# A change to a kernel

A Trainium2 kernel in Tile for eight cores. Each change is traced through the code before it is run; then its result is given, and at the end why.

## The inputs

From the reference program:

~~~python
kernel_name = 'mk_adj_resnorm_d2_adj_r2_1bdeec'
~~~

The reference program's inputs, by name, type and shape, before any split over the cores:

~~~text
x: bfloat16 [32, 256, 128]
adj: bfloat16 [32, 256, 256]
L0_gnn_w_se: bfloat16 [3, 128]
L0_gnn_b_se: bfloat16 [3]
L0_gnn_conv1_w: bfloat16 [128, 128, 1]
L0_gnn_bn1_g: bfloat16 [128]
L0_gnn_bn1_b: bfloat16 [128]
L0_gnn_bn1_m: bfloat16 [128]
L0_gnn_bn1_v: bfloat16 [128]
L0_gnn_conv2_w: bfloat16 [128, 128, 17]
L0_gnn_bn2_g: bfloat16 [128]
L0_gnn_bn2_b: bfloat16 [128]
L0_gnn_bn2_m: bfloat16 [128]
L0_gnn_bn2_v: bfloat16 [128]
L0_gnn_w_msg: bfloat16 [128, 128]
L0_gnn_b_msg: bfloat16 [128]
L0_gnn_w_ih: bfloat16 [384, 256]
L0_gnn_b_ih: bfloat16 [384]
L0_gnn_w_hh: bfloat16 [384, 128]
L0_gnn_b_hh: bfloat16 [384]
L1_gnn_eps: bfloat16 [1]
L1_gnn_W1: bfloat16 [128, 256]
L1_gnn_b1: bfloat16 [256]
L1_gnn_W2: bfloat16 [256, 128]
L1_gnn_b2: bfloat16 [128]
~~~

## The kernel

This version passes the check below.

~~~python
import numpy as np
import concourse.bass as bass
import concourse.tile as tile
from concourse import mybir
from concourse.libnrt import PhysicalAddress
from concourse.replica_groups import get_dma_mask_from_physical, logical_to_physical_core_id
BF = mybir.dt.bfloat16
F32 = mybir.dt.float32
AF = mybir.ActivationFunctionType
OP = mybir.AluOpType
EPS = 1e-5
NB = 4
P = 128
NT = 9
def input_shard_spec():
    eight = ("core_a", "core_b", "hbm")
    return {"x": (eight, None, None), "adj": (eight, None, None)}
def _dist_masks():
    m = np.zeros((P, 8), np.float32)
    for p in range(P):
        t = (p % 32) // 3
        if t == 0:
            m[p, 0], m[p, 4] = 1, 2
        elif t == 1:
            m[p, 1], m[p, 7] = 1, -1
        elif t == 2:
            m[p, 2], m[p, 7] = 1, -1
        elif t == 3:
            m[p, 3], m[p, 5] = 1, -1
        elif t == 4:
            m[p, 3], m[p, 6] = 1, -1
    return m
def kernel(tc: tile.TileContext, ins: dict, outs: list) -> None:
    nc = tc.nc
    pe, act, dve, pool, sp = nc.tensor, nc.scalar, nc.vector, nc.gpsimd, nc.sync
    out = outs[0][:]
    ins = {k: v[:] for k, v in ins.items()}
    with (
        tc.sbuf_pool(name="sb", bufs=1) as sb,
        tc.sbuf_pool(name="wk", bufs=2) as wk,
        tc.psum_pool(name="ps", bufs=8) as ps,
    ):
        def bank(dt=F32, cols=None):
            return ps.tile([P, cols or (512 if dt == F32 else 1024)], dt, name="bank", tag="bank")
        x_nat = sb.tile([P, NB, 2, P], BF, name="x_nat")
        adj_nat = sb.tile([P, NB, 2, 256], BF, name="adj_nat")
        c2_nat = sb.tile([P, P, 17], BF, name="c2_nat")
        c1_nat = sb.tile([P, P], BF, name="c1_nat")
        wmsg_nat = sb.tile([P, P], BF, name="wmsg_nat")
        wih_nat = sb.tile([P, 3, 256], BF, name="wih_nat")
        whh_nat = sb.tile([P, 3, P], BF, name="whh_nat")
        w1 = sb.tile([P, 256], BF, name="w1")
        w2 = sb.tile([P, 2, P], BF, name="w2")
        wse_nat = sb.tile([3, P], BF, name="wse_nat")
        vec_a = sb.tile([8, P], BF, name="vec_a")
        vec_b = sb.tile([8, P], BF, name="vec_b")
        bmsg = sb.tile([1, P], BF, name="bmsg")
        b2_bc = sb.tile([P, P], BF, name="b2_bc")
        eps_bc = sb.tile([P, 1], BF, name="eps_bc")
        masks = sb.tile([P, 8], F32, name="masks")
        masks_dram = nc.inline_tensor(_dist_masks(), name="dist_masks")
        xv = ins["x"].rearrange("b (p j) d -> p b j d", j=2)
        av = ins["adj"].rearrange("b (p j) m -> p b j m", j=2)
        sp.dma_start(out=x_nat[:, 0:2], in_=xv[:, 0:2])
        act.dma_start(out=c1_nat[:], in_=ins["L0_gnn_conv1_w"].rearrange("o i k -> o (i k)"))
        sp.dma_start(out=x_nat[:, 2:4], in_=xv[:, 2:4])
        act.dma_start(out=c2_nat[:], in_=ins["L0_gnn_conv2_w"])
        for i, n in enumerate(("bn1_g", "bn1_b", "bn1_m", "bn1_v", "bn2_g", "bn2_b", "bn2_m", "bn2_v")):
            (sp if i % 2 else pool).dma_start(out=vec_a[i : i + 1, :], in_=ins["L0_gnn_" + n].unsqueeze(0))
        sp.dma_start(out=wse_nat[:], in_=ins["L0_gnn_w_se"])
        sp.dma_start(out=wmsg_nat[:], in_=ins["L0_gnn_w_msg"])
        sp.dma_start(out=bmsg[:], in_=ins["L0_gnn_b_msg"].unsqueeze(0))
        sp.dma_start(out=masks[:], in_=masks_dram[:, :])
        sp.dma_start(out=adj_nat[:, 0:2], in_=av[:, 0:2])
        sp.dma_start(out=adj_nat[:, 2:4], in_=av[:, 2:4])
        sp.dma_start(out=wih_nat[:], in_=ins["L0_gnn_w_ih"].rearrange("(g p) c -> p g c", p=P))
        sp.dma_start(out=whh_nat[:], in_=ins["L0_gnn_w_hh"].rearrange("(g p) c -> p g c", p=P))
        pool.dma_start(out=vec_b[0:3, :], in_=ins["L0_gnn_b_ih"].rearrange("(g p) -> g p", p=P))
        pool.dma_start(out=vec_b[3:6, :], in_=ins["L0_gnn_b_hh"].rearrange("(g p) -> g p", p=P))
        pool.dma_start(out=vec_b[6:8, :], in_=ins["L1_gnn_b1"].rearrange("(g p) -> g p", p=P))
        pool.dma_start(out=eps_bc[:], in_=ins["L1_gnn_eps"].unsqueeze(0).partition_broadcast(P))
        sp.dma_start(out=w1[:], in_=ins["L1_gnn_W1"])
        sp.dma_start(out=w2[:], in_=ins["L1_gnn_W2"].rearrange("(k p) d -> p k d", p=P))
        pool.dma_start(out=b2_bc[:], in_=ins["L1_gnn_b2"].unsqueeze(0).partition_broadcast(P))
        ident_f = sb.tile([P, P], F32, name="ident_f")
        ident = sb.tile([P, P], BF, name="ident")
        ones = sb.tile([1, P], BF, name="ones")
        dve.memset(ident_f[:], 0.0)
        pool.affine_select(
            out=ident_f[:], in_=ident_f[:], compare_op=OP.not_equal, fill=1.0, base=0,
            pattern=[[-1, P]], channel_multiplier=1,
        )
        dve.tensor_copy(ident[:], ident_f[:])
        dve.memset(ones[:], 1.0)
        mhalf = sb.tile([P, 8], F32, name="mhalf")
        dve.memset(mhalf[:], -0.5)
        hpad = sb.tile([P, 3, NB, 136], BF, name="hpad")
        pool.memset(hpad[:], 0.0)
        wse_rep = sb.tile([P, 32], BF, name="wse_rep")
        pool.memset(wse_rep[:], 0.0)
        every = sb.tile([P, NB, 8, 256], BF, name="every")
        pool.memset(every[:], 0.0)
        xT = sb.tile([P, NB, 2, P], BF, name="xT")
        for h in range(2):
            t = bank(BF)
            for k in range(4):
                b, j = 2 * h + k // 2, k % 2
                pe.transpose(t[:, k * P : (k + 1) * P], x_nat[:, b, j, :], ident[:])
            act.copy(xT[:, 2 * h : 2 * h + 2].rearrange("p b j n -> p (b j n)"), t[:, 0:512])
        c1T = sb.tile([P, P], BF, name="c1T")
        wmsgT = sb.tile([P, P], BF, name="wmsgT")
        t = bank(BF)
        pe.transpose(t[:, 0:P], c1_nat[:], ident[:])
        pe.transpose(t[:, P : 2 * P], wmsg_nat[:], ident[:])
        pe.transpose(t[:, 2 * P : 2 * P + 3], wse_nat[:], ident[0:3, 0:3])
        dve.tensor_copy(c1T[:], t[:, 0:P])
        dve.tensor_copy(wmsgT[:], t[:, P : 2 * P])
        dve.tensor_copy(
            wse_rep[:, 0:15].rearrange("p (r c) -> p r c", c=3),
            t[:, 2 * P : 2 * P + 3].unsqueeze(1).to_broadcast([P, 5, 3]),
        )
        bn = sb.tile([P, 2, 4], F32, name="bn")
        t = bank(BF)
        pe.transpose(t[:, 0:8], vec_a[:], ident[0:8, 0:8])
        dve.tensor_copy(bn[:].rearrange("p a b -> p (a b)"), t[:, 0:8])
        bns = sb.tile([P, 2, 1], F32, name="bns")
        bnt = sb.tile([P, 2, 1], F32, name="bnt")
        dve.tensor_scalar(bns[:], bn[:, :, 3:4], EPS, None, op0=OP.add)
        pool.tensor_tensor(bns[:, :, 0], bns[:, :, 0], mhalf[:, 0:2], op=OP.pow)
        dve.tensor_tensor(bns[:], bns[:], bn[:, :, 0:1], op=OP.mult)
        dve.tensor_tensor(bnt[:], bn[:, :, 2:3], bns[:], op=OP.mult)
        dve.tensor_tensor(bnt[:], bn[:, :, 1:2], bnt[:], op=OP.subtract)
        for h in range(2):
            t = bank()
            pe.matmul(t[:], c1T[:], xT[:, 2 * h : 2 * h + 2].rearrange("p b j n -> p (b j n)"), start=True, stop=True)
            tv = t[:].rearrange("p (b j n) -> p j b n", b=2, j=2)
            act.activation(
                hpad[:, 0:2, 2 * h : 2 * h + 2, 4:132], tv, AF.Relu, bias=bnt[:, 0, :], scale=bns[:, 0, :]
            )
            pool.tensor_tensor(
                hpad[:, 2, 2 * h : 2 * h + 2, 4:132], hpad[:, 0, 2 * h : 2 * h + 2, 4:132],
                hpad[:, 1, 2 * h : 2 * h + 2, 4:132], op=OP.add,
            )
        s_ps = bank()
        for b in range(NB):
            pe.matmul(
                s_ps[32 * b : 32 * b + 32, 0:256], wse_rep[:], xT[:, b].rearrange("p j n -> p (j n)"),
                start=True, stop=True,
            )
        sh = sb.tile([P, 256], BF, name="sh")
        q = sb.tile([P, 256], F32, name="q")
        qhi = sb.tile([P, 256], BF, name="qhi")
        qlo = sb.tile([P, 256], BF, name="qlo")
        tl = sb.tile([P, 256], F32, name="tl")
        tr = sb.tile([P, 256], F32, name="tr")
        L = sb.tile([P, 256], BF, name="L")
        R = sb.tile([P, 256], BF, name="R")
        dve.tensor_copy(sh[:], s_ps[:, 0:256])
        dve.tensor_tensor(q[:], sh[:], sh[:], op=OP.mult)
        dve.tensor_copy(qhi[:], q[:])
        dve.tensor_tensor(qlo[:], q[:], qhi[:], op=OP.subtract)
        mk = lambda i: masks[:, i : i + 1]
        pool.tensor_scalar(tl[:], sh[:], mk(0), mk(3), op0=OP.mult, op1=OP.add)
        pool.tensor_scalar(tr[:], sh[:], mk(4), mk(7), op0=OP.mult, op1=OP.add)
        dve.scalar_tensor_tensor(tl[:], qhi[:], mk(1), tl[:], op0=OP.mult, op1=OP.add)
        dve.scalar_tensor_tensor(L[:], qlo[:], mk(2), tl[:], op0=OP.mult, op1=OP.add)
        dve.scalar_tensor_tensor(tr[:], qhi[:], mk(5), tr[:], op0=OP.mult, op1=OP.add)
        dve.scalar_tensor_tensor(R[:], qlo[:], mk(6), tr[:], op0=OP.mult, op1=OP.add)
        A = sb.tile([P, NB, 2, 256], BF, name="A")
        for b in range(NB):
            t = bank()
            rows = slice(32 * b, 32 * b + 32)
            for i in range(2):
                pe.matmul(
                    t[:, 256 * i : 256 * i + 256], L[rows, i * P : (i + 1) * P], R[rows, :], start=True, stop=True,
                    tile_position=(32 * b, 0),
                )
            act.activation(A[:, b].rearrange("p i n -> p (i n)"), t[:], AF.Exp)
        adjT = sb.tile([P, NB, 2, 256], BF, name="adjT")
        AM = sb.tile([P, NB, 2, 256], BF, name="AM")
        for h in range(2):
            t = bank(BF)
            for bb in range(2):
                b = 2 * h + bb
                for i in range(2):
                    for j in range(2):
                        pe.transpose(
                            t[:, bb * 512 + i * 256 + j * P :][:, 0:P],
                            adj_nat[:, b, j, :].rearrange("p (q i) -> p i q", i=2)[:, i, :], ident[:],
                        )
            dve.tensor_copy(adjT[:, 2 * h : 2 * h + 2].rearrange("p b i n -> p (b i n)"), t[:])
            for bb in range(2):
                b = 2 * h + bb
                dve.tensor_tensor(AM[:, b], A[:, b], adjT[:, b], op=OP.mult)
        diag = sb.tile([P, P], BF, name="diag")
        e1 = sb.tile([P, 1], F32, name="e1")
        dve.tensor_scalar(e1[:], eps_bc[:], 1.0, None, op0=OP.add)
        dve.tensor_scalar(diag[:], ident_f[:], e1[:], None, op0=OP.mult)
        for b in range(NB):
            for i in range(2):
                blk = adjT[:, b, i, i * P : (i + 1) * P]
                pool.tensor_tensor(blk, blk, diag[:], op=OP.add)
        msg = sb.tile([P, NB, 2, P], BF, name="msg")
        xnmp = sb.tile([P, NB, 256], BF, name="xnmp")
        for h in range(2):
            t = bank()
            pe.matmul(
                t[:], ones[:], bmsg[:].unsqueeze(1).to_broadcast([1, 4, P]), start=True, stop=False,
            )
            for k in range(4):
                b, i = 2 * h + k // 2, k % 2
                pe.matmul(t[:, k * P : (k + 1) * P], xT[:, b, i, :], wmsgT[:], start=False, stop=k == 3)
            act.activation(msg[:, 2 * h : 2 * h + 2].rearrange("p b i e -> p (b i e)"), t[:], AF.Relu)
        E = sb.tile([P, NT, P], BF, name="E")
        D0 = sb.tile([P, NT, P], BF, name="D0")
        D1 = sb.tile([P, NT, P], BF, name="D1")
        O = sb.tile([P, 8, P], BF, name="O")
        for taps, dst in (((0, 2, 4, 6), E[:, 0:4]), ((8, 10, 12, 14, 16), E[:, 4:9]),
                          ((1, 3, 5, 7), O[:, 0:4]), ((9, 11, 13, 15), O[:, 4:8])):
            t = bank(BF)
            for n, k in enumerate(taps):
                pe.transpose(t[:, n * P : (n + 1) * P], c2_nat[:, :, k], ident[:])
            act.copy(dst.rearrange("p k o -> p (k o)"), t[:, 0 : len(taps) * P])
        dve.tensor_tensor(D0[:, 0:8], O[:], E[:, 0:8], op=OP.subtract)
        dve.tensor_scalar(D0[:, 8:9], E[:, 8:9], -1.0, None, op0=OP.mult)
        dve.tensor_tensor(D1[:, 1:9], O[:], E[:, 1:9], op=OP.subtract)
        dve.tensor_scalar(D1[:, 0:1], E[:, 0:1], -1.0, None, op0=OP.mult)
        wihT = sb.tile([P, 2, 3, P], BF, name="wihT")
        whhT = sb.tile([P, 3, P], BF, name="whhT")
        t = bank(BF)
        for c in range(2):
            for g in range(3):
                pe.transpose(t[:, (c * 3 + g) * P :][:, 0:P], wih_nat[:, g, c * P : (c + 1) * P], ident[:])
        act.copy(wihT[:].rearrange("p c g o -> p (c g o)"), t[:, 0 : 6 * P])
        t = bank(BF)
        for g in range(3):
            pe.transpose(t[:, g * P : (g + 1) * P], whh_nat[:, g, :], ident[:])
        pe.transpose(t[:, 3 * P : 3 * P + 8], vec_b[:], ident[0:8, 0:8])
        dve.tensor_copy(whhT[:].rearrange("p g o -> p (g o)"), t[:, 0 : 3 * P])
        vb = sb.tile([P, 8], F32, name="vb")
        dve.tensor_copy(vb[:], t[:, 3 * P : 3 * P + 8])
        brz = sb.tile([P, 2], F32, name="brz")
        dve.tensor_tensor(brz[:], vb[:, 0:2], vb[:, 3:5], op=OP.add)
        dve.tensor_scalar(brz[:, 1:2], brz[:, 1:2], -1.0, None, op0=OP.mult)
        for h in range(2):
            t = bank()
            for bb in range(2):
                b = 2 * h + bb
                for i in range(2):
                    pe.matmul(
                        t[:, bb * 256 : bb * 256 + 256], msg[:, b, i, :], AM[:, b, i, :], start=i == 0, stop=i == 1
                    )
            dve.tensor_copy(xnmp[:, 2 * h : 2 * h + 2].rearrange("p b n -> p (b n)"), t[:])
        x2 = sb.tile([P, NB, 256], BF, name="x2")
        pool.tensor_scalar(x2[:], xT[:].rearrange("p b j n -> p b (j n)"), 2.0, 0.0, op0=OP.mult, op1=OP.add)
        outt = sb.tile([P, NB, 2, P], BF, name="outt")
        def layer_norm(srcs, dsts, nblk):
            st = wk.tile([P, nblk, 6], F32, name="st")
            mv = wk.tile([P, nblk, 2], F32, name="mv")
            rs = wk.tile([P, nblk], F32, name="rs")
            for k in range(nblk):
                dve.bn_stats(st[:, k, :], srcs(k))
                dve.bn_aggr(mv[:, k, :], st[:, k, :])
            dve.tensor_scalar(rs[:], mv[:, :, 1], EPS, None, op0=OP.add)
            pool.tensor_tensor(rs[:], rs[:], mhalf[:, 0:nblk], op=OP.pow)
            for k in range(nblk):
                dve.tensor_scalar(
                    dsts(k), srcs(k), mv[:, k, 0:1], rs[:, k : k + 1], op0=OP.subtract, op1=OP.mult
                )
        def gather(cc, every, outt, b):
            for arm in tc.SwitchCoreId([mybir.EngineType.Pool], n=128):
                r = arm.logical % 8
                first = arm.logical - r
                phys = [logical_to_physical_core_id(first + k) for k in range(8)]
                masks_in = [get_dma_mask_from_physical(p, phys[0]) for p in phys[1:]]
                root = PhysicalAddress.from_phys(phys[0])
                if r:
                    cc.remote_dma(
                        every[:, b, r, :], outt[:, b].rearrange("p j d -> p (j d)"), remote_sem=cc.sems[b],
                        pid=root.pnc, routing_id=root.rid, dma_engine_mask=masks_in[r - 1],
                    )
                else:
                    cc.wait_entry_barrier(synchronizes=[every[:, b]])
                    cc.wait_inc(cc.sems[b], sum(m.bit_count() for m in masks_in), acquire=[every[:, b]])
        with tc.collective(replica_groups=[list(range(8))], shared_outs=[every[:]], sems=NB) as cc:
            for h in range(2):
                bs = slice(2 * h, 2 * h + 2)
                flat = lambda a: a.rearrange("p b n -> p (b n)")
                m = bank()
                q0 = bank()
                for k in range(NT):
                    pe.matmul(m[:, 0:256], E[:, k, :], hpad[:, 2, bs, k : k + P], start=k == 0, stop=k == NT - 1)
                tm = wk.tile([P, 2, P], BF, name="tm")
                act.activation(
                    tm[:].rearrange("p b n -> p (b n)"), m[:, 0:256], AF.Identity, bias=bnt[:, 1, :], scale=bns[:, 1, :]
                )
                for j, D, src in ((0, D0, 1), (1, D1, 0)):
                    for k in range(NT):
                        pe.matmul(
                            q0[:, j * 256 : j * 256 + 256], D[:, k, :], hpad[:, src, bs, k : k + P],
                            start=k == 0, stop=k == NT - 1,
                        )
                u = wk.tile([P, 2, 2, P], BF, name="u")
                for b in range(2):
                    dve.tensor_tensor(
                        u[:, b], tm[:, b].unsqueeze(1).to_broadcast([P, 2, P]), xT[:, 2 * h + b], op=OP.add
                    )
                y = wk.tile([P, 2, 256], BF, name="y")
                qv = q0[:].rearrange("p (j b n) -> p b j n", j=2, b=2)
                for b in range(2):
                    dve.scalar_tensor_tensor(
                        y[:, b].rearrange("p (j n) -> p j n", j=2), qv[:, b], bns[:, 1, :], u[:, b],
                        op0=OP.mult, op1=OP.add,
                    )
                xc = wk.tile([P, 2, 256], BF, name="xc")
                dve.tensor_scalar(xc[:], y[:], 0.0, None, op0=OP.max)
                xTh = xT[:, bs].rearrange("p b j n -> p (b j n)")
                xnh = flat(xnmp[:, bs])
                xch = flat(xc[:])
                gh = bank()
                pe.matmul(gh[:], whhT[:, 2, :], xTh, start=True, stop=True)
                gr, gz, gn = bank(), bank(), bank()
                for g, t in ((0, gr), (1, gz)):
                    pe.matmul(t[:], whhT[:, g, :], xTh, start=True, stop=False)
                    pe.matmul(t[:], wihT[:, 1, g, :], xnh, start=False, stop=False)
                    pe.matmul(t[:], wihT[:, 0, g, :], xch, start=False, stop=True)
                pe.matmul(gn[:], wihT[:, 1, 2, :], xnh, start=True, stop=False)
                pe.matmul(gn[:], wihT[:, 0, 2, :], xch, start=False, stop=True)
                r = wk.tile([P, 512], BF, name="r")
                zc = wk.tile([P, 512], BF, name="zc")
                act.activation(r[:], gr[:], AF.Sigmoid, bias=brz[:, 0:1])
                act.activation(zc[:], gz[:], AF.Sigmoid, bias=brz[:, 1:2], scale=-1.0)
                un = wk.tile([P, 512], F32, name="un")
                dve.scalar_tensor_tensor(un[:], gh[:], vb[:, 5:6], r[:], op0=OP.add, op1=OP.mult)
                dve.tensor_tensor(un[:], gn[:], un[:], op=OP.add)
                nn = wk.tile([P, 512], BF, name="nn")
                act.activation(nn[:], un[:], AF.Tanh, bias=vb[:, 2:3])
                w = wk.tile([P, 512], BF, name="w")
                dve.tensor_tensor(w[:], xTh, nn[:], op=OP.subtract)
                dve.tensor_tensor(w[:], w[:], zc[:], op=OP.mult)
                v = wk.tile([P, 512], BF, name="v")
                dve.tensor_tensor(v[:], flat(x2[:, bs]), w[:], op=OP.subtract)
                t = bank(BF)
                for k in range(4):
                    pe.transpose(t[:, k * P : (k + 1) * P], v[:, k * P : (k + 1) * P], ident[:])
                x1 = wk.tile([P, 2, 2, P], BF, name="x1")
                layer_norm(
                    lambda k: t[:, k * P : (k + 1) * P], lambda k: x1[:, k // 2, k % 2, :], 4
                )
                x1b = wk.tile([P, 2, 2, P], F32, name="x1b")
                for k in range(4):
                    pool.tensor_tensor(x1b[:, k // 2, k % 2, :], x1[:, k // 2, k % 2, :], b2_bc[:], op=OP.add)
                ag = bank()
                for b in range(2):
                    for i in range(2):
                        pe.matmul(
                            ag[:, b * 256 : b * 256 + 256], x1[:, b, i, :], adjT[:, 2 * h + b, i, :],
                            start=i == 0, stop=i == 1,
                        )
                hT = wk.tile([P, 512], BF, name="hT")
                dve.tensor_copy(hT[:], ag[:])
                h1 = wk.tile([P, 2, 512], BF, name="h1")
                for k in range(2):
                    t1 = bank()
                    pe.matmul(t1[:], w1[:, k * P : (k + 1) * P], hT[:], start=True, stop=True)
                    if k == 0:
                        act.activation(h1[:, k, :], t1[:], AF.Relu, bias=vb[:, 6:7])
                    else:
                        dve.tensor_scalar(h1[:, k, :], t1[:], vb[:, 7:8], 0.0, op0=OP.add, op1=OP.max)
                o = bank()
                for n in range(4):
                    for k in range(2):
                        pe.matmul(
                            o[:, n * P : (n + 1) * P], h1[:, k, n * P : (n + 1) * P], w2[:, k, :],
                            start=k == 0, stop=k == 1,
                        )
                y2 = wk.tile([P, 4, P], F32, name="y2")
                dve.tensor_tensor(
                    y2[:].rearrange("p n d -> p (n d)"), o[:], x1b[:].rearrange("p b j d -> p (b j d)"), op=OP.add
                )
                layer_norm(lambda k: y2[:, k, :], lambda k: outt[:, 2 * h + k // 2, k % 2, :], 4)
                for b in (2 * h, 2 * h + 1):
                    gather(cc, every, outt, b)
            ov = out.rearrange("(r b) (p j) d -> b p r (j d)", b=NB, j=2)
            for b in range(NB):
                sp.dma_start(out=ov[b][:, 0, :], in_=outt[:, b].rearrange("p j d -> p (j d)"))
                sp.dma_start(out=ov[b][:, 1:8, :], in_=every[:, b, 1:8, :])
~~~

## The check

Each version is built for the chip and then run in the instruction-level simulator with its race detector on. The run must end, and the outputs must be finite and agree with the reference within bounds. A version can fail by a data race, a semaphore race, a deadlock, NaN or inf, wrong values, a read of memory that it has not written, or a refusal by the build. The simulator fills memory that was never written with NaN and refuses most reads of bytes that still belong to an earlier tile. Tile gives a tile its slot at its first write; tiles of one tag take their slots in the order in which the code first writes them, while other ready work may be reordered; a deadlock over slots is found when the kernel is built. The race detector takes semaphore waits and drains, with what follows from them, as order. Queue order serves between TensorE's matmuls and transposes, except in the row-tile case below; on another engine it does not order a compute instruction's write after an earlier compute instruction's read, whatever the distance. It also counts as data races, when nothing orders them, two engines on one PSUM bank and 32-partition quadrant, reads included; two matmuls from different row tiles of one tiling mode into one bank and quadrant; and two Pool instructions in which different Q7 cores both read or both write the same 16 partitions, the cores being counted from each operand's start partition. A wait on an engine's compute instruction covers its earlier compute instructions. Most reads of SBUF or PSUM bytes last written under another tensor's name are refused, padding included.

## Change 1, to the kernel above

~~~diff
--- before.py
+++ after.py
@@ -30,6 +30,8 @@
         elif t == 4:
             m[p, 3], m[p, 6] = 1, -1
     return m
+def _centering():
+    return (np.eye(P) - 1.0 / P).astype(np.float32)
 def kernel(tc: tile.TileContext, ins: dict, outs: list) -> None:
     nc = tc.nc
     pe, act, dve, pool, sp = nc.tensor, nc.scalar, nc.vector, nc.gpsimd, nc.sync
@@ -37,11 +39,34 @@
     ins = {k: v[:] for k, v in ins.items()}
     with (
         tc.sbuf_pool(name="sb", bufs=1) as sb,
-        tc.sbuf_pool(name="wk", bufs=2) as wk,
+        tc.sbuf_pool(name="wk", bufs=4) as wk,
         tc.psum_pool(name="ps", bufs=8) as ps,
     ):
-        def bank(dt=F32, cols=None):
-            return ps.tile([P, cols or (512 if dt == F32 else 1024)], dt, name="bank", tag="bank")
+        def bank(dt=F32):
+            return ps.tile([P, 512 if dt == F32 else 1024], dt, name="bank", tag="bank")
+        zeros = sb.tile([P, 512], BF, name="zeros")
+        dve.memset(zeros[:], 0.0)
+        ident_f = sb.tile([P, P], F32, name="ident_f")
+        ident = sb.tile([P, P], BF, name="ident")
+        pool.memset(ident_f[:], 0.0)
+        pool.affine_select(
+            out=ident_f[:], in_=ident_f[:], compare_op=OP.not_equal, fill=1.0, base=0,
+            pattern=[[-1, P]], channel_multiplier=1,
+        )
+        dve.tensor_copy(ident[:], ident_f[:])
+        cent2 = sb.tile([P, P], BF, name="cent2")
+        centm = sb.tile([P, P], BF, name="centm")
+        dve.tensor_scalar(cent2[:], ident_f[:], 2.0, -2.0 / P, op0=OP.mult, op1=OP.add)
+        dve.tensor_scalar(centm[:], ident_f[:], -1.0, 1.0 / P, op0=OP.mult, op1=OP.add)
+        ones = sb.tile([1, P], BF, name="ones")
+        dve.memset(ones[:], 1.0)
+        mhalf = sb.tile([P, 8], F32, name="mhalf")
+        dve.memset(mhalf[:], -0.5)
+        hpad = sb.tile([P, 3, NB, 136], BF, name="hpad")
+        dve.memset(hpad[:, :, :, 0:4], 0.0)
+        dve.memset(hpad[:, :, :, 132:136], 0.0)
+        wse_rep = sb.tile([P, 32], BF, name="wse_rep")
+        dve.memset(wse_rep[:], 0.0)
         x_nat = sb.tile([P, NB, 2, P], BF, name="x_nat")
         adj_nat = sb.tile([P, NB, 2, 256], BF, name="adj_nat")
         c2_nat = sb.tile([P, P, 17], BF, name="c2_nat")
@@ -52,25 +77,28 @@
         w1 = sb.tile([P, 256], BF, name="w1")
         w2 = sb.tile([P, 2, P], BF, name="w2")
         wse_nat = sb.tile([3, P], BF, name="wse_nat")
-        vec_a = sb.tile([8, P], BF, name="vec_a")
+        vec_a = [sb.tile([4, P], BF, name=f"vec_a{i}") for i in range(2)]
         vec_b = sb.tile([8, P], BF, name="vec_b")
         bmsg = sb.tile([1, P], BF, name="bmsg")
         b2_bc = sb.tile([P, P], BF, name="b2_bc")
         eps_bc = sb.tile([P, 1], BF, name="eps_bc")
         masks = sb.tile([P, 8], F32, name="masks")
         masks_dram = nc.inline_tensor(_dist_masks(), name="dist_masks")
+        every = sb.tile([P, NB, 8, 256], BF, name="every")
         xv = ins["x"].rearrange("b (p j) d -> p b j d", j=2)
         av = ins["adj"].rearrange("b (p j) m -> p b j m", j=2)
         sp.dma_start(out=x_nat[:, 0:2], in_=xv[:, 0:2])
-        act.dma_start(out=c1_nat[:], in_=ins["L0_gnn_conv1_w"].rearrange("o i k -> o (i k)"))
+        for i, n in enumerate(("v", "g", "m", "b")):
+            act.dma_start(out=vec_a[0][i : i + 1, :], in_=ins["L0_gnn_bn1_" + n].unsqueeze(0))
+        sp.dma_start(out=c1_nat[:], in_=ins["L0_gnn_conv1_w"].rearrange("o i k -> o (i k)"))
         sp.dma_start(out=x_nat[:, 2:4], in_=xv[:, 2:4])
-        act.dma_start(out=c2_nat[:], in_=ins["L0_gnn_conv2_w"])
-        for i, n in enumerate(("bn1_g", "bn1_b", "bn1_m", "bn1_v", "bn2_g", "bn2_b", "bn2_m", "bn2_v")):
-            (sp if i % 2 else pool).dma_start(out=vec_a[i : i + 1, :], in_=ins["L0_gnn_" + n].unsqueeze(0))
+        for i, n in enumerate(("v", "g", "m", "b")):
+            pool.dma_start(out=vec_a[1][i : i + 1, :], in_=ins["L0_gnn_bn2_" + n].unsqueeze(0))
         sp.dma_start(out=wse_nat[:], in_=ins["L0_gnn_w_se"])
+        sp.dma_start(out=c2_nat[:], in_=ins["L0_gnn_conv2_w"])
         sp.dma_start(out=wmsg_nat[:], in_=ins["L0_gnn_w_msg"])
+        sp.dma_start(out=masks[:], in_=masks_dram[:, :])
         sp.dma_start(out=bmsg[:], in_=ins["L0_gnn_b_msg"].unsqueeze(0))
-        sp.dma_start(out=masks[:], in_=masks_dram[:, :])
         sp.dma_start(out=adj_nat[:, 0:2], in_=av[:, 0:2])
         sp.dma_start(out=adj_nat[:, 2:4], in_=av[:, 2:4])
         sp.dma_start(out=wih_nat[:], in_=ins["L0_gnn_w_ih"].rearrange("(g p) c -> p g c", p=P))
@@ -82,71 +110,56 @@
         sp.dma_start(out=w1[:], in_=ins["L1_gnn_W1"])
         sp.dma_start(out=w2[:], in_=ins["L1_gnn_W2"].rearrange("(k p) d -> p k d", p=P))
         pool.dma_start(out=b2_bc[:], in_=ins["L1_gnn_b2"].unsqueeze(0).partition_broadcast(P))
-        ident_f = sb.tile([P, P], F32, name="ident_f")
-        ident = sb.tile([P, P], BF, name="ident")
-        ones = sb.tile([1, P], BF, name="ones")
-        dve.memset(ident_f[:], 0.0)
-        pool.affine_select(
-            out=ident_f[:], in_=ident_f[:], compare_op=OP.not_equal, fill=1.0, base=0,
-            pattern=[[-1, P]], channel_multiplier=1,
-        )
-        dve.tensor_copy(ident[:], ident_f[:])
-        dve.memset(ones[:], 1.0)
-        mhalf = sb.tile([P, 8], F32, name="mhalf")
-        dve.memset(mhalf[:], -0.5)
-        hpad = sb.tile([P, 3, NB, 136], BF, name="hpad")
-        pool.memset(hpad[:], 0.0)
-        wse_rep = sb.tile([P, 32], BF, name="wse_rep")
-        pool.memset(wse_rep[:], 0.0)
-        every = sb.tile([P, NB, 8, 256], BF, name="every")
-        pool.memset(every[:], 0.0)
+        t = bank()
+        for _ in range(7):
+            pe.matmul(t[:], zeros[:, 0:P], zeros[:], start=True, stop=True)
         xT = sb.tile([P, NB, 2, P], BF, name="xT")
+        xTb = xT[:].rearrange("p b j n -> p b (j n)")
         for h in range(2):
             t = bank(BF)
             for k in range(4):
                 b, j = 2 * h + k // 2, k % 2
                 pe.transpose(t[:, k * P : (k + 1) * P], x_nat[:, b, j, :], ident[:])
             act.copy(xT[:, 2 * h : 2 * h + 2].rearrange("p b j n -> p (b j n)"), t[:, 0:512])
+        bns, bnt = [], []
+        def batch_norm(i):
+            c = sb.tile([P, 4], F32, name=f"bn{i}")
+            s_ = sb.tile([P, 1], F32, name=f"bns{i}")
+            t_ = sb.tile([P, 1], F32, name=f"bnt{i}")
+            t = bank(BF)
+            pe.transpose(t[:, 0:4], vec_a[i][:], ident[0:4, 0:4])
+            dve.tensor_scalar(s_[:], t[:, 0:1], EPS, None, op0=OP.add)
+            pool.tensor_tensor(s_[:], s_[:], mhalf[:, 0:1], op=OP.pow)
+            dve.tensor_copy(c[:], t[:, 0:4])
+            dve.tensor_tensor(s_[:], s_[:], c[:, 1:2], op=OP.mult)
+            dve.tensor_tensor(t_[:], c[:, 2:3], s_[:], op=OP.mult)
+            dve.tensor_tensor(t_[:], c[:, 3:4], t_[:], op=OP.subtract)
+            bns.append(s_)
+            bnt.append(t_)
+        batch_norm(0)
         c1T = sb.tile([P, P], BF, name="c1T")
-        wmsgT = sb.tile([P, P], BF, name="wmsgT")
         t = bank(BF)
         pe.transpose(t[:, 0:P], c1_nat[:], ident[:])
-        pe.transpose(t[:, P : 2 * P], wmsg_nat[:], ident[:])
-        pe.transpose(t[:, 2 * P : 2 * P + 3], wse_nat[:], ident[0:3, 0:3])
         dve.tensor_copy(c1T[:], t[:, 0:P])
-        dve.tensor_copy(wmsgT[:], t[:, P : 2 * P])
-        dve.tensor_copy(
-            wse_rep[:, 0:15].rearrange("p (r c) -> p r c", c=3),
-            t[:, 2 * P : 2 * P + 3].unsqueeze(1).to_broadcast([P, 5, 3]),
-        )
-        bn = sb.tile([P, 2, 4], F32, name="bn")
-        t = bank(BF)
-        pe.transpose(t[:, 0:8], vec_a[:], ident[0:8, 0:8])
-        dve.tensor_copy(bn[:].rearrange("p a b -> p (a b)"), t[:, 0:8])
-        bns = sb.tile([P, 2, 1], F32, name="bns")
-        bnt = sb.tile([P, 2, 1], F32, name="bnt")
-        dve.tensor_scalar(bns[:], bn[:, :, 3:4], EPS, None, op0=OP.add)
-        pool.tensor_tensor(bns[:, :, 0], bns[:, :, 0], mhalf[:, 0:2], op=OP.pow)
-        dve.tensor_tensor(bns[:], bns[:], bn[:, :, 0:1], op=OP.mult)
-        dve.tensor_tensor(bnt[:], bn[:, :, 2:3], bns[:], op=OP.mult)
-        dve.tensor_tensor(bnt[:], bn[:, :, 1:2], bnt[:], op=OP.subtract)
         for h in range(2):
             t = bank()
             pe.matmul(t[:], c1T[:], xT[:, 2 * h : 2 * h + 2].rearrange("p b j n -> p (b j n)"), start=True, stop=True)
             tv = t[:].rearrange("p (b j n) -> p j b n", b=2, j=2)
             act.activation(
-                hpad[:, 0:2, 2 * h : 2 * h + 2, 4:132], tv, AF.Relu, bias=bnt[:, 0, :], scale=bns[:, 0, :]
+                hpad[:, 0:2, 2 * h : 2 * h + 2, 4:132], tv, AF.Relu, bias=bnt[0][:], scale=bns[0][:]
             )
-            pool.tensor_tensor(
+            dve.tensor_tensor(
                 hpad[:, 2, 2 * h : 2 * h + 2, 4:132], hpad[:, 0, 2 * h : 2 * h + 2, 4:132],
                 hpad[:, 1, 2 * h : 2 * h + 2, 4:132], op=OP.add,
             )
+        t = bank(BF)
+        pe.transpose(t[:, 0:3], wse_nat[:], ident[0:3, 0:3])
+        dve.tensor_copy(
+            wse_rep[:, 0:15].rearrange("p (r c) -> p r c", c=3), t[:, 0:3].unsqueeze(1).to_broadcast([P, 5, 3])
+        )
         s_ps = bank()
         for b in range(NB):
-            pe.matmul(
-                s_ps[32 * b : 32 * b + 32, 0:256], wse_rep[:], xT[:, b].rearrange("p j n -> p (j n)"),
-                start=True, stop=True,
-            )
+            pe.matmul(s_ps[32 * b : 32 * b + 32, 0:256], wse_rep[:], xTb[:, b], start=True, stop=True)
         sh = sb.tile([P, 256], BF, name="sh")
         q = sb.tile([P, 256], F32, name="q")
         qhi = sb.tile([P, 256], BF, name="qhi")
@@ -155,17 +168,36 @@
         tr = sb.tile([P, 256], F32, name="tr")
         L = sb.tile([P, 256], BF, name="L")
         R = sb.tile([P, 256], BF, name="R")
+        mk = lambda i: masks[:, i : i + 1]
         dve.tensor_copy(sh[:], s_ps[:, 0:256])
+        pool.tensor_scalar(tl[:], sh[:], mk(0), mk(3), op0=OP.mult, op1=OP.add)
+        pool.tensor_scalar(tr[:], sh[:], mk(4), mk(7), op0=OP.mult, op1=OP.add)
         dve.tensor_tensor(q[:], sh[:], sh[:], op=OP.mult)
         dve.tensor_copy(qhi[:], q[:])
         dve.tensor_tensor(qlo[:], q[:], qhi[:], op=OP.subtract)
-        mk = lambda i: masks[:, i : i + 1]
-        pool.tensor_scalar(tl[:], sh[:], mk(0), mk(3), op0=OP.mult, op1=OP.add)
-        pool.tensor_scalar(tr[:], sh[:], mk(4), mk(7), op0=OP.mult, op1=OP.add)
         dve.scalar_tensor_tensor(tl[:], qhi[:], mk(1), tl[:], op0=OP.mult, op1=OP.add)
+        dve.scalar_tensor_tensor(tr[:], qhi[:], mk(5), tr[:], op0=OP.mult, op1=OP.add)
         dve.scalar_tensor_tensor(L[:], qlo[:], mk(2), tl[:], op0=OP.mult, op1=OP.add)
-        dve.scalar_tensor_tensor(tr[:], qhi[:], mk(5), tr[:], op0=OP.mult, op1=OP.add)
         dve.scalar_tensor_tensor(R[:], qlo[:], mk(6), tr[:], op0=OP.mult, op1=OP.add)
+        batch_norm(1)
+        c2_s = sb.tile([P, P, 17], BF, name="c2_s")
+        dve.tensor_scalar(
+            c2_s[:].rearrange("p i k -> p (i k)"), c2_nat[:].rearrange("p i k -> p (i k)"), bns[1][:], None, op0=OP.mult
+        )
+        E = sb.tile([P, NT, P], BF, name="E")
+        D0 = sb.tile([P, NT, P], BF, name="D0")
+        D1 = sb.tile([P, NT, P], BF, name="D1")
+        O = sb.tile([P, 8, P], BF, name="O")
+        for taps, dst in (((0, 2, 4, 6), E[:, 0:4]), ((8, 10, 12, 14, 16), E[:, 4:9]),
+                          ((1, 3, 5, 7), O[:, 0:4]), ((9, 11, 13, 15), O[:, 4:8])):
+            t = bank(BF)
+            for n, k in enumerate(taps):
+                pe.transpose(t[:, n * P : (n + 1) * P], c2_s[:, :, k], ident[:])
+            act.copy(dst.rearrange("p k o -> p (k o)"), t[:, 0 : len(taps) * P])
+        dve.tensor_tensor(D0[:, 0:8], O[:], E[:, 0:8], op=OP.subtract)
+        dve.tensor_scalar(D0[:, 8:9], E[:, 8:9], -1.0, None, op0=OP.mult)
+        dve.tensor_tensor(D1[:, 1:9], O[:], E[:, 1:9], op=OP.subtract)
+        dve.tensor_scalar(D1[:, 0:1], E[:, 0:1], -1.0, None, op0=OP.mult)
         A = sb.tile([P, NB, 2, 256], BF, name="A")
         for b in range(NB):
             t = bank()
@@ -200,6 +232,10 @@
             for i in range(2):
                 blk = adjT[:, b, i, i * P : (i + 1) * P]
                 pool.tensor_tensor(blk, blk, diag[:], op=OP.add)
+        wmsgT = sb.tile([P, P], BF, name="wmsgT")
+        t = bank(BF)
+        pe.transpose(t[:, 0:P], wmsg_nat[:], ident[:])
+        dve.tensor_copy(wmsgT[:], t[:, 0:P])
         msg = sb.tile([P, NB, 2, P], BF, name="msg")
         xnmp = sb.tile([P, NB, 256], BF, name="xnmp")
         for h in range(2):
@@ -211,20 +247,15 @@
                 b, i = 2 * h + k // 2, k % 2
                 pe.matmul(t[:, k * P : (k + 1) * P], xT[:, b, i, :], wmsgT[:], start=False, stop=k == 3)
             act.activation(msg[:, 2 * h : 2 * h + 2].rearrange("p b i e -> p (b i e)"), t[:], AF.Relu)
-        E = sb.tile([P, NT, P], BF, name="E")
-        D0 = sb.tile([P, NT, P], BF, name="D0")
-        D1 = sb.tile([P, NT, P], BF, name="D1")
-        O = sb.tile([P, 8, P], BF, name="O")
-        for taps, dst in (((0, 2, 4, 6), E[:, 0:4]), ((8, 10, 12, 14, 16), E[:, 4:9]),
-                          ((1, 3, 5, 7), O[:, 0:4]), ((9, 11, 13, 15), O[:, 4:8])):
-            t = bank(BF)
-            for n, k in enumerate(taps):
-                pe.transpose(t[:, n * P : (n + 1) * P], c2_nat[:, :, k], ident[:])
-            act.copy(dst.rearrange("p k o -> p (k o)"), t[:, 0 : len(taps) * P])
-        dve.tensor_tensor(D0[:, 0:8], O[:], E[:, 0:8], op=OP.subtract)
-        dve.tensor_scalar(D0[:, 8:9], E[:, 8:9], -1.0, None, op0=OP.mult)
-        dve.tensor_tensor(D1[:, 1:9], O[:], E[:, 1:9], op=OP.subtract)
-        dve.tensor_scalar(D1[:, 0:1], E[:, 0:1], -1.0, None, op0=OP.mult)
+        for h in range(2):
+            t = bank()
+            for bb in range(2):
+                b = 2 * h + bb
+                for i in range(2):
+                    pe.matmul(
+                        t[:, bb * 256 : bb * 256 + 256], msg[:, b, i, :], AM[:, b, i, :], start=i == 0, stop=i == 1
+                    )
+            act.copy(xnmp[:, 2 * h : 2 * h + 2].rearrange("p b n -> p (b n)"), t[:])
         wihT = sb.tile([P, 2, 3, P], BF, name="wihT")
         whhT = sb.tile([P, 3, P], BF, name="whhT")
         t = bank(BF)
@@ -242,32 +273,117 @@
         brz = sb.tile([P, 2], F32, name="brz")
         dve.tensor_tensor(brz[:], vb[:, 0:2], vb[:, 3:5], op=OP.add)
         dve.tensor_scalar(brz[:, 1:2], brz[:, 1:2], -1.0, None, op0=OP.mult)
-        for h in range(2):
-            t = bank()
-            for bb in range(2):
-                b = 2 * h + bb
-                for i in range(2):
+        for b in range(NB):
+            pool.memset(every[:, b].rearrange("p r f -> p (r f)").bitcast(F32), 0.0)
+        outt = sb.tile([P, NB, 2, P], BF, name="outt")
+        xc = sb.tile([P, NB, 256], BF, name="xc")
+        def conv2(h):
+            bs = slice(2 * h, 2 * h + 2)
+            m, q0 = bank(), bank()
+            for k in range(NT):
+                pe.matmul(m[:, 0:256], E[:, k, :], hpad[:, 2, bs, k : k + P], start=k == 0, stop=k == NT - 1)
+            tm = wk.tile([P, 2, P], BF, name="tm")
+            act.copy(tm[:].rearrange("p b n -> p (b n)"), m[:, 0:256])
+            u = wk.tile([P, 2, 2, P], BF, name="u")
+            for b in range(2):
+                pool.tensor_tensor(
+                    u[:, b], tm[:, b].unsqueeze(1).to_broadcast([P, 2, P]), xT[:, 2 * h + b], op=OP.add
+                )
+            first = True
+            for j, D, src in ((0, D0, 1), (1, D1, 0)):
+                for k in range(NT):
                     pe.matmul(
-                        t[:, bb * 256 : bb * 256 + 256], msg[:, b, i, :], AM[:, b, i, :], start=i == 0, stop=i == 1
+                        q0[:, j * 256 : j * 256 + 256], D[:, k, :], hpad[:, src, bs, k : k + P],
+                        start=first, stop=False,
                     )
-            dve.tensor_copy(xnmp[:, 2 * h : 2 * h + 2].rearrange("p b n -> p (b n)"), t[:])
-        x2 = sb.tile([P, NB, 256], BF, name="x2")
-        pool.tensor_scalar(x2[:], xT[:].rearrange("p b j n -> p b (j n)"), 2.0, 0.0, op0=OP.mult, op1=OP.add)
-        outt = sb.tile([P, NB, 2, P], BF, name="outt")
-        def layer_norm(srcs, dsts, nblk):
+                    first = False
+            for j in range(2):
+                pe.matmul(q0[:, j * 256 : j * 256 + 256], ident[:], u[:, :, j, :], start=False, stop=j == 1)
+            act.activation(
+                xc[:, bs].rearrange("p b (j n) -> p j b n", j=2), q0[:].rearrange("p (j b n) -> p j b n", j=2, b=2),
+                AF.Relu, bias=bnt[1][:],
+            )
+        def gates(b):
+            rg, zn = bank(), bank()
+            r_, g_, z_, n_ = rg[:, 0:256], rg[:, 256:512], zn[:, 0:256], zn[:, 256:512]
+            x_, p_, c_ = xTb[:, b], xnmp[:, b], xc[:, b]
+            pe.matmul(r_, whhT[:, 0, :], x_, start=True, stop=False)
+            pe.matmul(g_, whhT[:, 2, :], x_, start=False, stop=False)
+            pe.matmul(z_, whhT[:, 1, :], x_, start=True, stop=False)
+            pe.matmul(r_, wihT[:, 1, 0, :], p_, start=False, stop=False)
+            pe.matmul(z_, wihT[:, 1, 1, :], p_, start=False, stop=False)
+            pe.matmul(n_, wihT[:, 1, 2, :], p_, start=False, stop=False)
+            pe.matmul(r_, wihT[:, 0, 0, :], c_, start=False, stop=True)
+            pe.matmul(z_, wihT[:, 0, 1, :], c_, start=False, stop=False)
+            pe.matmul(n_, wihT[:, 0, 2, :], c_, start=False, stop=True)
+            r = wk.tile([P, 256], BF, name="r")
+            zc = wk.tile([P, 256], BF, name="zc")
+            act.activation(r[:], r_, AF.Sigmoid, bias=brz[:, 0:1])
+            act.activation(zc[:], z_, AF.Sigmoid, bias=brz[:, 1:2], scale=-1.0)
+            un = wk.tile([P, 256], BF, name="un")
+            dve.scalar_tensor_tensor(un[:], g_, vb[:, 5:6], r[:], op0=OP.add, op1=OP.mult)
+            pe.matmul(n_, ident[:], un[:], start=False, stop=True, skip_group_check=True)
+            nn = wk.tile([P, 256], BF, name="nn")
+            act.activation(nn[:], n_, AF.Tanh, bias=vb[:, 2:3])
+            w = wk.tile([P, 256], BF, name="w")
+            dve.tensor_tensor(w[:], x_, nn[:], op=OP.subtract)
+            pz = wk.tile([P, 256], BF, name="pz")
+            dve.tensor_tensor(pz[:], w[:], zc[:], op=OP.mult)
+            return pz
+        def stats(src, nblk):
             st = wk.tile([P, nblk, 6], F32, name="st")
             mv = wk.tile([P, nblk, 2], F32, name="mv")
             rs = wk.tile([P, nblk], F32, name="rs")
             for k in range(nblk):
-                dve.bn_stats(st[:, k, :], srcs(k))
+                dve.bn_stats(st[:, k, :], src(k))
+            for k in range(nblk):
                 dve.bn_aggr(mv[:, k, :], st[:, k, :])
             dve.tensor_scalar(rs[:], mv[:, :, 1], EPS, None, op0=OP.add)
             pool.tensor_tensor(rs[:], rs[:], mhalf[:, 0:nblk], op=OP.pow)
-            for k in range(nblk):
+            return mv, rs
+        def second_layer(b, pz):
+            c = bank()
+            for j in range(2):
+                cs = slice(j * P, (j + 1) * P)
+                pe.matmul(c[:, cs], xT[:, b, j, :], cent2[:], start=j == 0, stop=False)
+                pe.matmul(c[:, cs], pz[:, cs], centm[:], start=False, stop=j == 1)
+            _, rs = stats(lambda k: c[:, k * P : (k + 1) * P], 2)
+            x1 = wk.tile([P, 2, P], BF, name="x1")
+            dve.tensor_tensor(
+                x1[:], c[:, 0:256].rearrange("p (j d) -> p j d", j=2), rs[:].unsqueeze(2).to_broadcast([P, 2, P]),
+                op=OP.mult,
+            )
+            x1b = wk.tile([P, 2, P], BF, name="x1b")
+            pool.tensor_tensor(x1b[:], x1[:], b2_bc[:].unsqueeze(1).to_broadcast([P, 2, P]), op=OP.add)
+            ag = bank()
+            for i in range(2):
+                pe.matmul(ag[:, 0:256], x1[:, i, :], adjT[:, b, i, :], start=i == 0, stop=i == 1)
+            hT = wk.tile([P, 256], BF, name="hT")
+            act.copy(hT[:], ag[:, 0:256])
+            h1 = wk.tile([P, 2, 256], BF, name="h1")
+            for k in range(2):
+                t1 = bank()
+                pe.matmul(t1[:, 0:256], w1[:, k * P : (k + 1) * P], hT[:], start=True, stop=True)
+                if k == 0:
+                    act.activation(h1[:, k, :], t1[:, 0:256], AF.Relu, bias=vb[:, 6:7])
+                else:
+                    dve.tensor_scalar(h1[:, k, :], t1[:, 0:256], vb[:, 7:8], 0.0, op0=OP.add, op1=OP.max)
+            o = bank()
+            pe.matmul(o[:, 0:256], ident[:], x1b[:].rearrange("p j d -> p (j d)"), start=True, stop=False)
+            for k in range(2):
+                for j in range(2):
+                    pe.matmul(
+                        o[:, j * P : (j + 1) * P], h1[:, k, j * P : (j + 1) * P], w2[:, k, :],
+                        start=False, stop=k == 1 and j == 1,
+                    )
+            mv, rs = stats(lambda k: o[:, k * P : (k + 1) * P], 2)
+            for j in range(2):
                 dve.tensor_scalar(
-                    dsts(k), srcs(k), mv[:, k, 0:1], rs[:, k : k + 1], op0=OP.subtract, op1=OP.mult
+                    outt[:, b, j, :], o[:, j * P : (j + 1) * P], mv[:, j, 0:1], rs[:, j : j + 1],
+                    op0=OP.subtract, op1=OP.mult,
                 )
-        def gather(cc, every, outt, b):
+        ov = out.rearrange("(r b) (p j) d -> b p r (j d)", b=NB, j=2)
+        def gather(cc, b):
             for arm in tc.SwitchCoreId([mybir.EngineType.Pool], n=128):
                 r = arm.logical % 8
                 first = arm.logical - r
@@ -282,106 +398,20 @@
                 else:
                     cc.wait_entry_barrier(synchronizes=[every[:, b]])
                     cc.wait_inc(cc.sems[b], sum(m.bit_count() for m in masks_in), acquire=[every[:, b]])
+            sp.dma_start(out=ov[b][:, 0, :], in_=outt[:, b].rearrange("p j d -> p (j d)"))
+            sp.dma_start(out=ov[b][:, 1:8, :], in_=every[:, b, 1:8, :])
         with tc.collective(replica_groups=[list(range(8))], shared_outs=[every[:]], sems=NB) as cc:
-            for h in range(2):
-                bs = slice(2 * h, 2 * h + 2)
-                flat = lambda a: a.rearrange("p b n -> p (b n)")
-                m = bank()
-                q0 = bank()
-                for k in range(NT):
-                    pe.matmul(m[:, 0:256], E[:, k, :], hpad[:, 2, bs, k : k + P], start=k == 0, stop=k == NT - 1)
-                tm = wk.tile([P, 2, P], BF, name="tm")
-                act.activation(
-                    tm[:].rearrange("p b n -> p (b n)"), m[:, 0:256], AF.Identity, bias=bnt[:, 1, :], scale=bns[:, 1, :]
-                )
-                for j, D, src in ((0, D0, 1), (1, D1, 0)):
-                    for k in range(NT):
-                        pe.matmul(
-                            q0[:, j * 256 : j * 256 + 256], D[:, k, :], hpad[:, src, bs, k : k + P],
-                            start=k == 0, stop=k == NT - 1,
-                        )
-                u = wk.tile([P, 2, 2, P], BF, name="u")
-                for b in range(2):
-                    dve.tensor_tensor(
-                        u[:, b], tm[:, b].unsqueeze(1).to_broadcast([P, 2, P]), xT[:, 2 * h + b], op=OP.add
-                    )
-                y = wk.tile([P, 2, 256], BF, name="y")
-                qv = q0[:].rearrange("p (j b n) -> p b j n", j=2, b=2)
-                for b in range(2):
-                    dve.scalar_tensor_tensor(
-                        y[:, b].rearrange("p (j n) -> p j n", j=2), qv[:, b], bns[:, 1, :], u[:, b],
-                        op0=OP.mult, op1=OP.add,
-                    )
-                xc = wk.tile([P, 2, 256], BF, name="xc")
-                dve.tensor_scalar(xc[:], y[:], 0.0, None, op0=OP.max)
-                xTh = xT[:, bs].rearrange("p b j n -> p (b j n)")
-                xnh = flat(xnmp[:, bs])
-                xch = flat(xc[:])
-                gh = bank()
-                pe.matmul(gh[:], whhT[:, 2, :], xTh, start=True, stop=True)
-                gr, gz, gn = bank(), bank(), bank()
-                for g, t in ((0, gr), (1, gz)):
-                    pe.matmul(t[:], whhT[:, g, :], xTh, start=True, stop=False)
-                    pe.matmul(t[:], wihT[:, 1, g, :], xnh, start=False, stop=False)
-                    pe.matmul(t[:], wihT[:, 0, g, :], xch, start=False, stop=True)
-                pe.matmul(gn[:], wihT[:, 1, 2, :], xnh, start=True, stop=False)
-                pe.matmul(gn[:], wihT[:, 0, 2, :], xch, start=False, stop=True)
-                r = wk.tile([P, 512], BF, name="r")
-                zc = wk.tile([P, 512], BF, name="zc")
-                act.activation(r[:], gr[:], AF.Sigmoid, bias=brz[:, 0:1])
-                act.activation(zc[:], gz[:], AF.Sigmoid, bias=brz[:, 1:2], scale=-1.0)
-                un = wk.tile([P, 512], F32, name="un")
-                dve.scalar_tensor_tensor(un[:], gh[:], vb[:, 5:6], r[:], op0=OP.add, op1=OP.mult)
-                dve.tensor_tensor(un[:], gn[:], un[:], op=OP.add)
-                nn = wk.tile([P, 512], BF, name="nn")
-                act.activation(nn[:], un[:], AF.Tanh, bias=vb[:, 2:3])
-                w = wk.tile([P, 512], BF, name="w")
-                dve.tensor_tensor(w[:], xTh, nn[:], op=OP.subtract)
-                dve.tensor_tensor(w[:], w[:], zc[:], op=OP.mult)
-                v = wk.tile([P, 512], BF, name="v")
-                dve.tensor_tensor(v[:], flat(x2[:, bs]), w[:], op=OP.subtract)
-                t = bank(BF)
-                for k in range(4):
-                    pe.transpose(t[:, k * P : (k + 1) * P], v[:, k * P : (k + 1) * P], ident[:])
-                x1 = wk.tile([P, 2, 2, P], BF, name="x1")
-                layer_norm(
-                    lambda k: t[:, k * P : (k + 1) * P], lambda k: x1[:, k // 2, k % 2, :], 4
-                )
-                x1b = wk.tile([P, 2, 2, P], F32, name="x1b")
-                for k in range(4):
-                    pool.tensor_tensor(x1b[:, k // 2, k % 2, :], x1[:, k // 2, k % 2, :], b2_bc[:], op=OP.add)
-                ag = bank()
-                for b in range(2):
-                    for i in range(2):
-                        pe.matmul(
-                            ag[:, b * 256 : b * 256 + 256], x1[:, b, i, :], adjT[:, 2 * h + b, i, :],
-                            start=i == 0, stop=i == 1,
-                        )
-                hT = wk.tile([P, 512], BF, name="hT")
-                dve.tensor_copy(hT[:], ag[:])
-                h1 = wk.tile([P, 2, 512], BF, name="h1")
-                for k in range(2):
-                    t1 = bank()
-                    pe.matmul(t1[:], w1[:, k * P : (k + 1) * P], hT[:], start=True, stop=True)
-                    if k == 0:
-                        act.activation(h1[:, k, :], t1[:], AF.Relu, bias=vb[:, 6:7])
-                    else:
-                        dve.tensor_scalar(h1[:, k, :], t1[:], vb[:, 7:8], 0.0, op0=OP.add, op1=OP.max)
-                o = bank()
-                for n in range(4):
-                    for k in range(2):
-                        pe.matmul(
-                            o[:, n * P : (n + 1) * P], h1[:, k, n * P : (n + 1) * P], w2[:, k, :],
-                            start=k == 0, stop=k == 1,
-                        )
-                y2 = wk.tile([P, 4, P], F32, name="y2")
-                dve.tensor_tensor(
-                    y2[:].rearrange("p n d -> p (n d)"), o[:], x1b[:].rearrange("p b j d -> p (b j d)"), op=OP.add
-                )
-                layer_norm(lambda k: y2[:, k, :], lambda k: outt[:, 2 * h + k // 2, k % 2, :], 4)
-                for b in (2 * h, 2 * h + 1):
-                    gather(cc, every, outt, b)
-            ov = out.rearrange("(r b) (p j) d -> b p r (j d)", b=NB, j=2)
-            for b in range(NB):
-                sp.dma_start(out=ov[b][:, 0, :], in_=outt[:, b].rearrange("p j d -> p (j d)"))
-                sp.dma_start(out=ov[b][:, 1:8, :], in_=every[:, b, 1:8, :])
+            conv2(0)
+            p0 = gates(0)
+            p1 = gates(1)
+            second_layer(0, p0)
+            conv2(1)
+            p2 = gates(2)
+            second_layer(1, p1)
+            p3 = gates(3)
+            gather(cc, 0)
+            second_layer(2, p2)
+            gather(cc, 1)
+            second_layer(3, p3)
+            gather(cc, 2)
+            gather(cc, 3)
~~~

### Trace

1. The hunks, in order.
 - `_centering` is added and nothing calls it.
 - Pool `wk` goes from 2 to 4 buffers, and `bank` loses `cols`.
 - `zeros`, `ident_f`, `ident`, `cent2`, `centm`, `ones`, `mhalf`, the `hpad` edges and `wse_rep` are set up first.
 - `vec_a` becomes two `[4, P]` tiles with rows v, g, m, b. DMAs change queue, and seven warm-up matmuls write one bank.
 - `batch_norm(i)` fills `bns[i]` and `bnt[i]`. The `hpad` sum moves to DVE, and the `wse_nat` transpose gets its own bank.
 - `c2_s` is `c2_nat` scaled by `bns[1]`. `E`, `O`, `D0`, `D1` are built from it earlier.
 - `wmsgT` and `xnmp` move, and `every` is cleared in four F32 memsets.
 - The body becomes `conv2`, `gates`, `stats` and `second_layer`. `gather` now also issues the output DMAs.

2. Setup. `ident_f` is cleared by Pool, then read and rewritten by `pool.affine_select`. Could different Q7 cores cross here? Both operands start at partition 0, so each core keeps its own 16 partitions, and Tile tracks the read after write. `cent2` has diagonal 2 - 2/128 = 127/64 and off-diagonal -1/64. `centm` has -127/128 and 1/128. All four are exact in bf16.

3. `hpad`: is every byte written before it is read? The edges 0:4 and 132:136 are cleared for all three planes and four graphs. Planes 0 and 1 get 4:132 from the activation, and plane 2 gets 4:132 from the DVE add. Tap k=0 reads 0:128, k=4 reads 4:132, and k=8 reads 8:136. Every byte has a writer in the tile's own name.

4. Batch norm. The transpose of `[4, P]` with `ident[0:4, 0:4]` gives `[P, 4]`. Four bf16 elements make an even count, so the slot pairs are aligned words. Column 0 is v, giving s = (v+eps)^-0.5, then times column 1 (g). Next t = m*s, then b - t. This agrees with the old arithmetic. The Pool `pow` touches SBUF only. The `wse_nat` transpose writes three elements; the Trainium skill's PSUM page says an odd count zeroes the half-word after the last, which is column 3, and nothing reads it.

5. Folding `bns[1]` into the weights: is the partition of `c2_nat` the output channel? The load keeps `o` on the partition, and `pe.transpose(..., c2_s[:, :, k], ident[:])` then gives `[i, o]`. Scaling each partition by `bns[1]` therefore scales each output channel. `batch_norm(1)` precedes it. `m` and `q0` thus arrive scaled, and `bnt[1]` is added once, in the final Relu. Formerly it entered once through `tm`, so the sum is unchanged.

6. `conv2` bank `q0`. The first matmul, j=0 and k=0, has start=True and clears the bank's bits. The j=0 taps accumulate in 0:256. The first j=1 tap, start=False on 256:512, finds clear bits and overwrites; the next eight add. Then `ident` times `u[:, :, j, :]` adds 256 columns in (b, n) order, which is the column order of `q0[:, j*256:...]`. The Relu writes `xc` through p j b n views on both sides. `u` is made by Pool from `tm` and `xT`, both in SBUF. Stop falls on the last matmul of the bank.

7. `gates`, bank `rg`. `r_` starts, and `g_` in columns 256:512 is first written with start=False onto cleared bits, so it overwrites. Two more matmuls complete `r_`. Bank `zn`: `z_` starts, and the first `n_` matmul overwrites while the second adds. No second start occurs in either bank, so no partial sum loses its bits.

8. `pe.matmul(n_, ident[:], un[:], start=False, stop=True, skip_group_check=True)`: does it accumulate after the stop? The same PSUM page says stop has no effect on the bits, and DVE and ACT leave them alone. The `n_` bits are still set, so it adds. Could this write meet ACT's read of `z_` in the same bank? Tile serializes two engines on one bank of a tensor, so the write waits for `zc`. In `rg`, DVE reads `g_` only with `r` available, which follows ACT's read. `un` and `ident` are both bf16. The bank conflict closes.

9. Values of the gate and first norm. Old v = 2x - (x - n)zc. New c = xT·cent2 + pz·centm, the same v with its row mean subtracted. With `xT[:, b, j, :]` stationary the output is `[n, d]`, as the old transpose gave. The variance is unchanged and the mean is zero, so multiplying by `rs` alone is sufficient. Bank `c` starts at j=0 only; at j=1 the first matmul overwrites cleared columns 128:256. The DVE product has one PSUM input, with `rs` broadcast from SBUF.

10. `second_layer`. `ag` uses i=0 start and i=1 add. `o` starts with the identity matmul over 0:256, setting all bits, and the four `w2` products add. `x1b` is bf16, a small rounding change. `stats` indexes `[P, 2]`, and its readers use j=0 and 1.

11. Slots. There are eight banks. `conv2(0)` takes m and q0, the two `gates` calls take rg and zn each, and `second_layer(0)` takes c, ag, t1, t1, o. Does any older bank need a newer one to be freed? q0 needs tm from the older m; `zn` needs `un` from its older neighbour `rg`; ag needs x1 from the older c. Every release depends only on older banks, so the chain advances. In `wk`, `pz` has four tiles in four slots. `st`, `mv` and `rs` have eight uses, and the fifth follows readers of the first that need nothing later. The warm-up bank has no reader and is released by its matmuls.

12. The gather. `every[:, b]` is 8*256 bf16 = 1024 F32 words, cleared under the tile's own name before the collective. Are remote bytes able to arrive before the clear? The `shared_outs`, the entry barrier and `wait_inc` with `acquire` on `every[:, b]` stay, one semaphore per b. Core r writes slot r of slice b, and SP reads 1:8 of that slice after the acquire. Slot 0 is not read.

13. A cycle through Pool? At the root, `gather(cc, 0)` waits for peers' slice 0. Peers send it after their own `second_layer(0)`, which needs nothing from later root work. For b=3 the same holds, since all compute precedes it. No circular wait appears.

14. Forecast: no fault is established. The riskiest new access is the late accumulate into `n_` beside ACT's read of `z_`, closed by same-bank serialization and the still-set bits. The remaining doubt is acceptance of the unusual group flags; the banks `q0`, `rg`, `zn` and `c` each have one start and a final stop, with the late matmul exempted explicitly. The version is expected to pass.

Verdict before the run: it passes the check (chance of passing: 80 in 100).

### Result

The version passed the check.

## Why change 1 passed

A near version read memory that it had not written, or went out of bounds:

~~~text
concourse.bass_interp.WorkerFailure: Worker process crashed during simulation: 2 (exit code 1), 3 (exit code 1)
Worker 2 raised RuntimeError: Attempt to read data for sbuf tensor every_142 (id: 32) accessed memory that's uninitialized
(The other workers' errors are in this exception's `raised`, and on stderr.)
~~~

From that version to this one:

~~~diff
--- before.py
+++ after.py
@@ -274,4 +274,6 @@
         dve.tensor_tensor(brz[:], vb[:, 0:2], vb[:, 3:5], op=OP.add)
         dve.tensor_scalar(brz[:, 1:2], brz[:, 1:2], -1.0, None, op0=OP.mult)
+        for b in range(NB):
+            pool.memset(every[:, b].rearrange("p r f -> p (r f)").bitcast(F32), 0.0)
         outt = sb.tile([P, NB, 2, P], BF, name="outt")
         xc = sb.tile([P, NB, 256], BF, name="xc")
~~~

The version is most exposed at `every`, because the change removes `pool.memset(every[:], 0.0)` from the setup. Every core runs `sp.dma_start(out=ov[b][:, 1:8, :], in_=every[:, b, 1:8, :])`, but only the root's arm, `r == 0`, announces incoming data with `cc.wait_inc(..., acquire=[every[:, b]])`. The sends target `root.pnc`, so on the seven other cores no peer's write is shown filling slots 1 to 7. There the store reads whatever the core itself put into `every`.

The line that keeps this right is `pool.memset(every[:, b].rearrange("p r f -> p (r f)").bitcast(F32), 0.0)`, run for all four b. Each call covers 8*256 bf16 elements, 1024 F32 words per partition, so all of `every` has a local writer before the collective opens.

The near version differs only by lacking these two lines. Its message says that workers 2 and 3 crashed, and prints worker 2's error, a read of uninitialized memory in sbuf tensor `every_142`; worker 3's error is not printed. The message does not name the reading instruction, but the `every[:, b, 1:8, :]` store is the only read of `every` in the printed kernel, and at the root the peers fill the slots that it reads. The deciding rule, that bytes must be written before they are read, comes from the check and the message.

On a chip. No chip run of this version is shown, and a pass in the simulator leaves that open.

The trace in hindsight. The forecast was right, but its closing step named the late accumulate into `n_` as the riskiest access; the neighbouring run points to `every`. Step 12 mentions the clear, yet asks only whether remote bytes arrive before it, and says "SP reads 1:8 of that slice after the acquire". As order that holds on every core, because an access after the join waits for the largest count over the arms and the join pads the others up to it; but only in the `r == 0` arm does the count stand for data, and the other seven cores read their own zeros, which the step does not say. Step 13's "`gather(cc, 0)` waits for peers' slice 0" is false: `wait_inc` by default executes nothing and holds no engine; later accesses to the acquired buffer wait. Step 14's doubt about the group flags is settled by the pass. The bank steps 6 to 8 hold.

To carry over. When a change moves or removes the clear of a gather buffer, check on each core, not only the root, who writes every slot that the common output DMA reads.
